# A change to a kernel

A Trainium2 kernel in Tile. Each change is traced through the code before it is run; then its result is given, and at the end why.

## The inputs

The reference program's inputs, by name, type and shape:

~~~text
x: float32 [6250, 128]
src: int32 [200000]
dst: int32 [200000]
edge_attr_128: float32 [200000, 128]
L0_gnn_W: float32 [128, 384]
L0_gnn_b: float32 [128]
L1_gnn_W1_l: float32 [128, 128]
L1_gnn_b1: float32 [128]
L1_gnn_W1_r: float32 [128, 128]
L1_gnn_W2_l: float32 [128, 128]
L1_gnn_b2: float32 [128]
L1_gnn_W2_r: float32 [128, 128]
~~~

## The kernel

This version passes the check below. Parts that the changes do not touch are left out, as marked.

~~~python
from contextlib import ExitStack
import concourse.bass as bass
import concourse.tile as tile
from concourse import mybir
from concourse._compat import with_exitstack
from concourse.expressions import smin
from concourse.masks import make_identity
F32 = mybir.dt.float32
F16 = mybir.dt.float16
BF16 = mybir.dt.bfloat16
F32R = mybir.dt.float32r
I32 = mybir.dt.int32
I16 = mybir.dt.int16
U8 = mybir.dt.uint8
# ... lines 15 to 18 left out
IN_ORDER = mybir.DependencyInfo(mybir.DependencyClass.NoSync, mybir.DependencyReason.DATA)
P = 128
D = 128
U = 8
EG = P * U
FBW = 448
CH = 4
PAD = 1 << 20
EPS = 1e-5
# ... lines 28 to 38 stand in the diff
RUN = 14
XB = 4
TAIL = 64
AHEAD = 2
FIRSTS = 4
HALF = 256
REGIONS = (
# ... lines 46 to 64 left out
def kernel_body(ctx: ExitStack, tc: tile.TileContext, x, srcl, dstl, edge, w0t, b0, w1l, b1, w1r, w2l, b2, w2r, out):
    nc = tc.nc
    N = x.shape[0]
    E = edge.shape[0]
    NB = -(-N // P)
    NP = NB * P
    NJ = -(-NB // NC3)
    G = srcl.shape[1] // U
    GU = G * U
    NR = len(REGIONS)
# ... lines 75 to 82 stand in the diff
        if i * RUN < GC:
            regions.append((i * RUN, min((i + 1) * RUN, GC) if i + 1 < NR else GC) + reg)
    stretches = []
    for g0, g1, *reg in regions:
        for g in range(g0, g1, reg[2]):
# ... lines 88 to 94 stand in the diff
    EARLY = NS - 6
# ... lines 96 to 110 stand in the diff
    begin_of = {place[k][0]: slot_of[k] for k in reversed(order)}
    unit_d = dram.tile([GU + 2], F32, name="unit_d")
    at_d = dram.tile([GU], F32, name="at_d")
    limits_d = dram.tile([3, NR], F32, name="limits_d")
    x1_d = dram.tile([NP, D], F32, name="x1_d")
    gen = ctx.enter_context(tc.tile_pool(name="gen", bufs=1))
    trip_i = gen.tile([1, 1], I32, name="trip_i")
    fast = ExitStack()
    const = fast.enter_context(tc.tile_pool(name="const", bufs=1))
    small = fast.enter_context(tc.tile_pool(name="small", bufs=4))
    work = fast.enter_context(tc.tile_pool(name="work", bufs=2))
    keep = fast.enter_context(tc.tile_pool(name="keep", bufs=1))
    ident = const.tile([P, P], F32, name="ident")
    w_sb = [const.tile([P, 2 * D], F32, name=f"w{i}_sb") for i in range(3)]
    we_sb = const.tile([P, D], F32, name="we_sb")
    b_sb = [const.tile([P, D], F32, name=f"b{i}_sb") for i in range(3)]
    eps = const.tile([P, 1], F32, name="eps")
# ... lines 128 to 134 stand in the diff
    c_early = keep.tile([P, P, NJ], I32, name="c_early")
    build = ExitStack()
    lists = build.enter_context(tc.tile_pool(name="lists", bufs=1))
    p_e = lists.tile([P, GC, U, 2], F16, name="p_e")
    q_e = lists.tile([P, GC, U, 2], F16, name="q_e")
    w_e = lists.tile([P, GC, U, 2], I16, name="w_e")
    rel = lists.tile([P, G, U], F16, name="rel")
    at_i = lists.tile([1, places], I32, name="at_i")
# ... lines 143 to 150 stand in the diff
    setup = ExitStack()
    once = setup.enter_context(tc.tile_pool(name="setup", bufs=1))
    spsum = setup.enter_context(tc.tile_pool(name="spsum", bufs=1, space=bass.MemoryType.PSUM))
    unit = once.tile([1, G, U], F32, name="unit")
    at = once.tile([1, G, U], F32, name="at")
    room = once.tile([1, G, U], F32, name="room")
    far = once.tile([P, GU], F32, name="far")
    starts, seam, most = (once.tile([1, NS], F32, name=name) for name in ("starts", "seam", "most"))
    q_n = once.tile([P, GU], F16, name="q_n")
    p_n = once.tile([P, GU], F16, name="p_n")
    w_n = once.tile([P, GU], F16, name="w_n")
    shift = once.tile([P, EG + U], F16, name="shift")
    dst_i = once.tile([P, GU], I32, name="dst_i")
    src_i = once.tile([P, GU], I32, name="src_i")
    b_i = once.tile([P, GU], I32, name="b_i")
    j_i = once.tile([P, GU], I32, name="j_i")
# ... lines 167 to 172 left out
    for g0, g1, n, w, k, sw, win in regions:
# ... lines 174 to 183 left out
    for key, t in [*pick.items(), *pick_l.items()]:
# ... lines 185 to 193 left out
        whole = -(-unused // (P * n)) if key[1] == 0 else 0
        empty = -(-unused // (P * n))
        if key[1] == 0:
            nc.gpsimd.affine_select(
                out=t3, in_=t3, compare_op=ALU.is_equal, fill=0.0, base=0, pattern=[[e, P // e], [0, e]], channel_multiplier=-1
            )
            nc.gpsimd.memset(t3[:, :empty, :], 0.0)
        else:
            nc.gpsimd.affine_select(
                out=t3, in_=t3, compare_op=ALU.is_equal, fill=0.0, base=pad_p, pattern=[[0, P // e], [0, e]], channel_multiplier=-1
            )
            if empty < P // e:
                nc.gpsimd.memset(t3[:, empty:, :], 0.0)
    nc.gpsimd.memset(shift, 0.0)
    nc.gpsimd.affine_select(
# ... lines 209 to 214 stand in the diff
    for i, (wl, wr) in enumerate(((w1l, w1r), (w2l, w2r))):
        nc.scalar.dma_start(w_sb[i + 1][:, :D], wl)
        nc.scalar.dma_start(w_sb[i + 1][:, D:], wr)
    for i, b in enumerate((b0, b1, b2)):
        nc.scalar.dma_start(b_sb[i], bass.AP(tensor=b.tensor, offset=b.offset, ap=[[0, P], [1, D]]))
    by_u = lambda t: t.rearrange("p (u g) -> p g u", u=U)
    by_g = lambda t: t.rearrange("p (g u) -> p g u", u=U)
# ... lines 222 to 225 left out
    nc.vector.tensor_scalar(j_i, b_i, 171.0, None, op0=ALU.mult)
    nc.vector.tensor_scalar(j_i, j_i, 9, None, op0=ALU.arith_shift_right)
    nc.vector.scalar_tensor_tensor(by_u(w_n), by_g(j_i), -float(NC3), by_g(b_i), op0=ALU.mult, op1=ALU.add)
    d3 = dst_f.rearrange("p (g u) -> p g u", u=U)
    picked = spsum.tile([P, 2, 512], F32, name="picked")
    def firsts(k, g0, g1, n):
        full = min(g1, G - 1) if unused else g1
        if full > g0:
            nc.tensor.matmul(picked[:, k, g0:full], pick[n], d3[:, g0:full, 0], start=True, stop=True)
        if full < g1:
            nc.tensor.matmul(picked[:, k, full:g1], pick_l[n, 0], d3[:, full:g1, 0], start=True, stop=False)
            nc.tensor.matmul(picked[:, k, full:g1], pick_l[n, 1], d3[:, full:g1, pad_u], start=False, stop=True)
    runs = []
    for g0, g1, n in [r[:3] for r in regions]:
        if runs and runs[-1][2] == n:
            runs[-1] = (runs[-1][0], g1, n)
        else:
            runs.append((g0, g1, n))
    for g0, g1, n in runs:
        firsts(0, g0, g1, n)
    firsts(1, 0, G, U)
    nc.gpsimd.memset(eps, EPS)
    nc.vector.tensor_copy(first, picked[:, :, :G])
    lined = spsum.tile([1, U, 256], F32, name="lined")
    for t in range(U):
        nc.tensor.matmul(lined[:, t, :G], ident[:, 16 * t : 16 * t + 1], first[:, 0, :], start=True, stop=True)
    for k in range(0, U, 2):
        nc.scalar.copy(unit[:, :, k : k + 2].rearrange("o g t -> o t g"), lined[:, k : k + 2, :G])
    def from_first(to, k):
        nc.vector.tensor_tensor(
            to.rearrange("p (g u) -> p g u", u=U),
            d3,
            first[:, k, :].unsqueeze(2).to_broadcast([P, G, U]),
            op=ALU.subtract,
        )
    from_first(far, 0)
    nc.vector.scalar_tensor_tensor(far, far, float(NJ), j_i, op0=ALU.mult, op1=ALU.add)
    nc.vector.tensor_scalar(by_u(q_n), far.rearrange("p (g u) -> p g u", u=U), NONE, None, op0=ALU.min)
    for z, lay in ((p_n, p_e), (q_n, q_e), (w_n, w_e)):
        for s0 in range(0, U, 2):
            pt = spsum.tile([P, 2, 256], F32, name="pt", bufs=2)
# ... lines 267 to 272 left out
            to = lay[:, :, s0 : s0 + 2, :].rearrange("p g s t -> p s g t")
# ... lines 274 to 279 left out
    nc.vector.tensor_scalar(rel.rearrange("p g u -> p (g u)"), far, NONE, None, op0=ALU.min)
    si = 0
    while si < NS:
        g0, k = stretches[si][:2]
# ... lines 284 to 286 left out
        units = unit[:, g0 : g0 + m * k].rearrange("o (m j) u -> o m (j u)", j=k)
        nc.vector.tensor_copy(starts[:, si : si + m], units[:, :, 0])
        if si == 0:
            nc.vector.memset(starts[:, 0:1], 0.0)
        nc.vector.tensor_tensor(
            at[:, g0 : g0 + m * k].rearrange("o (m j) u -> o m (j u)", j=k),
            units,
            starts[:, si : si + m].unsqueeze(2).to_broadcast([1, m, k * U]),
            op=ALU.subtract,
# ... lines 296 to 302 stand in the diff
            flat(room)[:, g0 * U : g1 * U : n],
            0.0,
            float(NJ),
            op0=ALU.max,
            op1=ALU.mult,
        )
    for g, ng, n, w, k, sw, win in stretches[-2:]:
        nc.vector.tensor_scalar(at[:, g : g + ng], at[:, g : g + ng], float(regions[-1][5] - sw), None, op0=ALU.add)
    nc.vector.tensor_copy(first_i, unit[:, :, 0])
    nc.vector.memset(seam[:, 0:1], 0.0)
    nc.vector.tensor_tensor(seam[:, 1:], starts[:, 1:], starts[:, : NS - 1], op=ALU.subtract)
# ... lines 314 to 320 stand in the diff
    nc.sync.dma_start(unit_d[1 : GU + 1].unsqueeze(0), flat(unit))
    for end, u in ((0, 0), (GU + 1, GU - 1)):
        nc.sync.dma_start(unit_d[end : end + 1].unsqueeze(0), flat(unit)[:, u : u + 1])
    nc.sync.dma_start(at_d.unsqueeze(0), flat(at))
    nc.vector.memset(bad, 0.0)
    nc.vector.memset(worse, 0.0)
    nc.vector.tensor_scalar(
        bad[:, 1:2], starts[:, NS - 1 : NS], -1.0, float(NC * P - TAIL), op0=ALU.mult, op1=ALU.add
# ... lines 329 to 334 stand in the diff
        return normed_to_rows(xt, deviations(moments(xt)))
    def moments(xt):
        st = small.tile([P, 6], F32, name="st")
        nc.vector.bn_stats(st, xt)
        mv = small.tile([P, 2], F32, name="mv")
        nc.vector.bn_aggr(mv, st)
        return mv
    def deviations(mv):
        rstd = small.tile([P, 2], F32, name="rstd")
        nc.scalar.activation(rstd[:, 0:1], mv[:, 1:2], AF.Sqrt, bias=eps, scale=1.0)
        return mv, rstd
    def normed_to_rows(xt, pair):
        mv, rstd = pair
        nc.vector.reciprocal(rstd[:, 0:1], rstd[:, 0:1])
        nc.vector.scalar_tensor_tensor(rstd[:, 1:2], mv[:, 0:1], -1.0, rstd[:, 0:1], op0=ALU.mult, op1=ALU.mult)
# ... lines 350 to 373 stand in the diff
        nc.sync.dma_start(xt[:n, :], x[b * P : b * P + n, :])
        return xt
    edges = build.enter_context(tc.tile_pool(name="edges", bufs=5))
    zeroed = build.enter_context(tc.tile_pool(name="zeroed", bufs=1))
    rings = build.enter_context(tc.tile_pool(name="rings", bufs=1))
    hots = build.enter_context(tc.tile_pool(name="hots", bufs=3))
    HP = U * WINMAX + P - WINMAX
    HP += HP % 2
    padded = [zeroed.tile([P, HP], F32, name=f"hot{i}") for i in range(3)]
    ring_of = {}
    for i in (1, 2, 3, 4):
        if i == 1:
            end_ring = rings.tile([P, ENDS[1] * NJ], I32, name="end_ring")
        else:
            ring_of[(NS - i) % 3] = rings.tile([P, SWMAX * NJ], I32, name=f"ring{i}")
    for t in [ring_of[0], *padded, ring_of[1], ring_of[2], end_ring]:
        nc.gpsimd.memset(t.bitcast(F32), 0.0)
    bpsum = build.enter_context(tc.tile_pool(name="bpsum", bufs=2, space=bass.MemoryType.PSUM))
# ... lines 392 to 395 left out
    def group_values(ap, engine, most):
        _, values = nc.values_load_multi_w_load_instructions(
# ... lines 398 to 400 left out
    def onehots(to, index, n, m):
        nc.vector.tensor_tensor(
            to.rearrange("p t (c two) -> p t c two", two=2),
            iota[:, :m].rearrange("p (c two) -> p c two", two=2).unsqueeze(1).to_broadcast([P, n, m // 2, 2]),
            index.unsqueeze(2).to_broadcast([P, n, m // 2, 2]),
            op=ALU.is_equal,
        )
    def weigh(hot, g, m):
        pairs = hot.rearrange("p t (c two) -> p t c two", two=2)
        nc.vector.tensor_tensor(
            pairs, pairs, w_e[:, g].bitcast(BF16).unsqueeze(2).to_broadcast([P, U, m // 2, 2]), op=ALU.mult
        )
    def carries():
# ... lines 414 to 421 stand in the diff
            nc.vector.tensor_tensor(
                carry[:, 1 + i * half : 1 + (i + 1) * half],
                flat_q[:, T1 - 1 + i * half : T1 - 1 + (i + 1) * half],
                pu[:, :half].unsqueeze(2).to_broadcast([P, half, 2]),
                op=ALU.subtract,
            )
            if i == 0:
                nc.vector.tensor_tensor(
                    carry[:, 0:1],
                    flat_q[:, T1 - 2 : T1 - 1],
# ... lines 432 to 437 stand in the diff
        e = edges.tile([P, U, D], F32, name="edge_t")
        at_e = min(g * EG, E - EG)
        nc.sync.dma_start(e, edge[at_e : at_e + EG, :].rearrange("(p u) f -> p u f", u=U))
        hot = padded[g % len(padded)]
        nc.vector.tensor_tensor(
            hot[:, : U * win].rearrange("p (u w) -> p u w", w=win),
            iota[:, :win].unsqueeze(1).to_broadcast([P, U, win]),
            rel[:, g, :].unsqueeze(2).to_broadcast([P, U, win]),
            op=ALU.is_equal,
        )
        ps = bpsum.tile([P, 512], F32, name="pe", bufs=2)
        for u in range(U):
            behind = yield
            mm = nc.tensor.matmul(ps[:, :P], e[:, u, :], hot[:, u * win : u * win + P], start=u == 0, stop=u == U - 1)
            if behind is not None:
                tc.add_manual_dep(mm.ins, behind.name, IN_ORDER, reason="in turn with the counts")
        if g % FIRSTS == 0:
            bases[:] = group_values(first_i[0:1, g : min(g + FIRSTS, G)], ET.DVE, N - 1)
        to = aggE[:, bass.ds(bases[g % FIRSTS], win)]
# ... lines 457 to 475 left out
    def load_chunk(i):
        if i * XB >= NB:
            return
        xc = edges.tile([P, XB, D], F32, name="x_c", bufs=2)
        b0, b1 = i * XB, min((i + 1) * XB, NB)
        whole = b1 if last == P or b1 < NB else b1 - 1
        if whole < b1:
            nc.gpsimd.memset(xc[:, whole - b0, :], 0.0)
            nc.sync.dma_start(xc[:last, whole - b0, :], x[whole * P :, :])
        if whole > b0:
            nc.sync.dma_start(xc[:, : whole - b0, :], x[b0 * P : whole * P, :].rearrange("(b p) f -> p b f", p=P))
        chunks[i] = xc
    def first_layer(b):
        if b % XB == 1:
# ... lines 490 to 496 stand in the diff
    before = None
    counted = None
    writes = []
    block = 0
    for i in range(2):
        load_chunk(i)
    for si, (g0, ng, n, w, k, sw, win) in enumerate(stretches):
        nq = NJ * w
        ring = ring_of[si % 3] if si < NS - 1 else end_ring
        wide_write = sw if si < NS - 1 else TAIL
        if before is not None and n > 1:
            v = value(seam_i[0:1, si : si + 1], ET.Pool, (SWMAX - 1) * NJ)
            nc.gpsimd.tensor_copy(ring[:, :NJ], before[:, bass.ds(v, NJ)])
# ... lines 510 to 515 stand in the diff
            sq = hots.tile([P, U, NQ + NQ % 2], BF16, name="sq")
            onehots(sq[:, :, :even], q_e[:, g], U, even)
            if nq < P and n > 1:
                weigh(sq[:, :, :even], g, even)
            else:
                weigh(sp, g, P)
            here = at_i[0:1, place_of(g) : place_of(g) + U // n]
            if n > 1:
                to_put = group_values(here, ET.Activation, (sw - w) * NJ)
                to_add = group_values(here, ET.Pool, (sw - w) * NJ)
            elif g == g0:
                of_stretch = at_i[0:1, place_of(g) : place_of(g) + ng * U]
                to_put = group_values(of_stretch, ET.Activation, (sw - w) * NJ)
# ... lines 529 to 537 left out
            for j in range(0, len(live), 2):
                units = live[j : j + 2]
                pu = bpsum.tile([P, 2 * HALF], F32, name="pu", bufs=6)
                for i, t0 in enumerate(units):
                    for t in range(t0, t0 + n):
                        mm = nc.tensor.matmul(
# ... lines 544 to 549 left out
                    if n == 1:
                        slot = t0 + 1 if t0 != live[0] else 1
                        for j0, (sp_b, t) in enumerate(last_tiles):
                            mm = nc.tensor.matmul(
# ... lines 554 to 565 left out
                for i, t0 in enumerate(units):
# ... lines 567 to 569 left out
                    to = ring[:, bass.ds(to_add[t0 // n], NJ)]
                    add = nc.gpsimd.tensor_tensor(to, to, fore[:, i, :], op=ALU.add)
# ... lines 572 to 581 left out
            if g % 3 == 1 and block < NB:
                writes.append(first_layer(block))
# ... lines 584 to 586 left out
        else:
            begin = value(first_i[0:1, g0 : g0 + 1], ET.Pool, N - 1) * NJ
        write = nc.gpsimd.dma_start(counts_d[:, bass.ds(begin, wide_write * NJ)], ring[:, : wide_write * NJ])
        if si >= EARLY:
            tc.declare_no_dep(write.ins, group="early", reason="it begins behind the first block, or all is computed again")
            tc.add_to_no_dep_group("behind", write.ins)
        if si == EARLY - 1:
            tc.add_to_no_dep_group("early", load_counts(nc.gpsimd, c_early, 0).ins)
        before = ring
    assert block == NB and summed == GU and not writes
# ... lines 597 to 609 stand in the diff
            return
# ... lines 611 to 628 stand in the diff
        kind, p0, p1, engine = PIECES[q]
# ... lines 630 to 635 stand in the diff
        else:
            two = c4[:, 2 * p0 : 2 * p1, :, 2].rearrange("p (j two) d -> p j d two", two=2)
        wide[i, q] = t
        return copy(t[:, : p1 - p0], two)
    def split(g, on_pool=False):
        k0, k1 = g * SPLIT, min((g + 1) * SPLIT, NB)
        high = terms[:, k0:k1, :D]
        above = nc.scalar.copy(high, feats[:, k0:k1, :])
        engine = nc.gpsimd if on_pool else nc.vector
        below = engine.tensor_tensor(
            terms[:, k0:k1, D : 2 * D], feats[:, k0:k1, :], high.bitcast(F32), op=ALU.subtract
        )
        return above, below
# ... lines 649 to 655 stand in the diff
        at_t, at_w = ((40, 44) if begins else (38, 44)) if to_last == 1 else ((24, 32) if begins else (20, 28))
        dense = hT = None
# ... lines 658 to 663 stand in the diff
                next(chain, None)
                widen(i + 1, 3)
                widen(i + 1, 4)
                next(chain, None)
                fetch_own(i + 2)
                fetch_x(i + 2)
            for q, (to, piece) in enumerate(((i + 1, 5), (i + 2, 0), (i + 2, 1), (i + 2, 2))):
                if s == begin_of[q + 1]:
                    if q == 0:
# ... lines 673 to 678 stand in the diff
                if s == at_t:
                    hT, mm = transposed(h, psum.tile([P, P], F32, name="pt"))
# ... lines 681 to 687 stand in the diff
                tc.add_manual_dep(mm.ins, dense.ins.name, IN_ORDER, reason="when its operand should be there")
# ... lines 689 to 697 stand in the diff
        chains[i] = after(i)
# ... lines 699 to 706 stand in the diff
        y = work.tile([P, D], F32, name="y", bufs=3)
        nc.vector.tensor_reduce(y, ps[:, : NK * D].rearrange("p (k f) -> p f k", k=NK), AX.X, ALU.add)
        if layer == 0:
# ... lines 710 to 738 stand in the diff
            tests.append(all_right())
        elif at > 2:
            next(tests[1], None)
        xt = xts.pop(i)
        nc.vector.scalar_tensor_tensor(xt, y, 0.0, xt, op0=ALU.max, op1=ALU.add)
# ... lines 744 to 755 stand in the diff
        nexts = aggE[:, 2 * GU : 3 * GU].bitcast(I32)
        later(nc.gpsimd.memset(nexts[P - 32 :, GU - U :], PAD))
        later(nc.gpsimd.dma_start(nexts[: P - 1, :], dstl[1:, :]))
        later(nc.gpsimd.dma_start(nexts[P - 1 :, : GU - U], dstl[0:1, U:]))
        if unused:
            first_of_last = bass.AP(
                tensor=dstl.tensor, offset=dstl.offset + pad_p * GU + (G - 1) * U, ap=[[0, 1], [1, 1]]
            )
            later(nc.gpsimd.dma_start(nexts[P - 1 :, GU - 2 * U : GU - 2 * U + 1], first_of_last))
        RU = RUN * U
        assert NR * RU == GU
        rows = late.tile([NR, 5, RU], F32, name="rows")
        for i in range(3):
            later(nc.gpsimd.dma_start(rows[:, i], unit_d[i : i + GU].rearrange("(r e) -> r e", e=RU)))
        later(nc.gpsimd.dma_start(rows[:, 3], at_d.rearrange("(r e) -> r e", e=RU)))
# ... lines 771 to 779 left out
        for i, (g0, g1, n, w, k, sw, win) in enumerate(regions):
# ... lines 781 to 793 left out
        if unused:
            tail = dst[:, GU - U :]
# ... lines 796 to 803 left out
        wide = small.tile([P, NR], F32, name="wide", bufs=1)
# ... lines 805 to 841 left out
    def all_right():
# ... lines 843 to 846 left out
        for k, op in ((0, ALU.max), (1, ALU.add)):
            pf = psum.tile([P, P], F32, name="pf", tag="pt")
            nc.tensor.transpose(pf[:1, :], highest[:, k : k + 1], ident)
            nc.vector.tensor_reduce(bad[:, 4 + k : 5 + k], pf[:1, :], AX.X, op)
        nc.vector.tensor_scalar(bad[:, 5:6], bad[:, 5:6], float(E), None, op0=ALU.not_equal)
        nc.vector.tensor_scalar(bad, bad, 0.5, None, op0=ALU.is_gt)
        again = small.tile([1, 1], F32, name="again")
        nc.vector.tensor_reduce(again, bad, AX.X, ALU.max)
        again_i = small.tile([1, 1], I32, name="again_i")
        nc.vector.tensor_copy(again_i, again)
        yield
        again_d = dram.tile([1, 1], I32, name="again_d")
        nc.sync.dma_start(again_d, again_i)
        nc.sync.dma_start(trip_i, again_d)
    def highest_count(c):
        tops = c.bitcast(U8).rearrange("p d (j b) -> p (d j) b", b=4)[:, :, 3]
# ... lines 863 to 878 stand in the diff
        fetch_x(i)
    turns = {}
    def in_turn(engine, to):
        if engine in turns:
            tc.add_manual_dep(to.ins, turns[engine], IN_ORDER, reason="in the order in which TensorE asks for them")
        turns[engine] = to.ins.name
    for kind, q in FIRST_STEPS:
        if kind == "split":
            above, below = split(q)
            in_turn("ACT", above)
# ... lines 889 to 896 stand in the diff
        neighbours(i)
# ... lines 898 to 903 stand in the diff
        general(tc, tables, x, srcl, dstl, edge, w0t, b0, w1l, b1, w1r, w2l, b2, w2r, out)
def general(tc, tables, x, srcl, dstl, edge, w0t, b0, w1l, b1, w1r, w2l, b2, w2r, out):
    nc = tc.nc
    N = x.shape[0]
    E = edge.shape[0]
    NB = -(-N // P)
    NP = NB * P
    G = srcl.shape[1] // U
    NFB = -(-NP // FBW)
    NW = max(NP, NFB * FBW)
    chunks = [(c, min(CH, NB - c)) for c in range(0, NB, CH)]
    last = N - (NB - 1) * P
    with ExitStack() as ctx:
        const = ctx.enter_context(tc.tile_pool(name="gconst", bufs=1))
        keep = ctx.enter_context(tc.tile_pool(name="gkeep", bufs=1))
        small = ctx.enter_context(tc.tile_pool(name="gsmall", bufs=3))
        work = ctx.enter_context(tc.tile_pool(name="gwork", bufs=2))
        psum = ctx.enter_context(tc.tile_pool(name="gpsum", bufs=2, space=bass.MemoryType.PSUM))
        edges = ctx.enter_context(tc.tile_pool(name="gedges", bufs=2))
        hots = ctx.enter_context(tc.tile_pool(name="ghots", bufs=2))
        x_sb = keep.tile([P, NB, D], F32, name="x_sb")
        hT = keep.tile([P, NP], F32, name="hT_all")
        aggS = keep.tile([P, NW], F32, name="aggS")
        aggE = keep.tile([P, NW], F32, name="aggE_all")
# ... lines 928 to 938 left out
        ident = const.tile([P, P], F32, name="gident")
# ... lines 940 to 944 left out
        iota = const.tile([P, FBW], F32, name="giota")
        nc.gpsimd.iota(iota, pattern=[[1, FBW]], base=1, channel_multiplier=0, allow_small_or_imprecise_dtypes=True)
# ... lines 947 to 957 left out
        def keep_rows(h, c, n, table):
            nc.scalar.dma_start(table[c * P : (c + n) * P, :].rearrange("(b p) f -> p b f", p=P), h[:, :n, :])
            pt = psum.tile([P, CH * P], F32, name="gpt", tag="pt")
# ... lines 961 to 994 left out
        def sums(table, first):
            with tc.For_i(0, G, 1) as g:
                idx = small.tile([P, U], I32, name="idx")
                nc.vector.tensor_copy(idx, src_sb[:, bass.ds(g * U, U)])
                at = small.tile([P, U], F32, name="gat")
                nc.vector.tensor_copy(at, rel[:, bass.ds(g * U, U)])
                m = edges.tile([P, U, D], F32, name="msg", tag="msg")
                for u in range(U):
                    nc.gpsimd.indirect_dma_start(
                        out=m[:, u, :],
                        out_offset=None,
                        in_=table[:, :],
                        in_offset=bass.IndirectOffsetOnAxis(ap=idx[:, u : u + 1], axis=0),
# ... lines 1008 to 1015 left out
                for k in range(NFB):
# ... lines 1017 to 1020 left out
                    for u in range(U):
                        hot = hots.tile([P, FBW], F32, name="hotk", tag="hot")
# ... lines 1023 to 1027 left out
                    for acc, ps in [(a, q) for (_, a, _), q in zip(msgs, pss)] + ([(deg, pd)] if first else []):
                        to = acc[:, k * FBW : (k + 1) * FBW]
# ... lines 1030 to 1033 left out
        for c, n in chunks:
            at = slice(c * P, (c + n) * P)
# ... lines 1036 to 1046 left out
        def sage(c, n, wl, wr, bias):
            at = slice(c * P, (c + n) * P)
# ... lines 1049 to 1059 left out
        for c, n in chunks:
            add_relu(c, n, sage(c, n, "w2l", "w2r", "b2"))
            full = n if c + n < NB or last == P else n - 1
# ... lines 1063 to 1068 left out
def kernel(x, src, dst, edge_attr_128, L0_gnn_W, L0_gnn_b, L1_gnn_W1_l, L1_gnn_b1, L1_gnn_W1_r, L1_gnn_W2_l, L1_gnn_b2, L1_gnn_W2_r):
# ... lines 1070 to 1076 left out
    at = starts[:, None] + np.arange(EG)
# ... lines 1078 to 1106 left out
~~~

## The check

Each version is built for the chip and then run in the instruction-level simulator with its race detector on. The run must end, and the outputs must be finite and agree with the reference within bounds. A version can fail by a data race, a semaphore race, a deadlock, NaN or inf, wrong values, a read of memory that it has not written, or a refusal by the build. The simulator fills memory that was never written with NaN and refuses most reads of bytes that still belong to an earlier tile. Tile gives a tile its slot at its first write; tiles of one tag take their slots in the order in which the code first writes them, while other ready work may be reordered; a deadlock over slots is found when the kernel is built.

## Change 1, to the kernel above

~~~diff
--- before.py
+++ after.py
@@ -28,11 +28,19 @@
 NK = 2
 NC3 = 3
 PIECES = (("pair", 0, 4, 1), ("pair", 4, 8, 0), ("pair", 8, 12, 1), ("pair", 12, 17, 1), ("third", 0, 4, 0), ("third", 4, 8, 1))
+GC = 184
+GT = 183
+LISTS = ((1466, 1484), (1483, 1501), (1499, 1518), (1517, 1535), (1533, 1550), (1549, 1563))
+BT = 3
+ROWS = 3
+TESTS = 12
+AT_ROWS, AT_SUMS, AT_CHAIN = 28, 24, 25
+FROM = 4
 FIRST_STEPS = (
     (0, 0), ("split", 0), ("split", 1), ("split", 2), (0, 1), (0, 2), (0, 3), ("split", 3), ("split", 4), (0, 4), (0, 5),
     ("split", 5), ("split", 6), (1, 0), (1, 1), (1, 2),
 )
-WIDE = 5
+WIDE = 4
 WIDES = (5, 6)
 SPLIT = 8
 NONE = 2047.0
@@ -75,8 +83,14 @@
     last = N - (NB - 1) * P
     unused = G * EG - E
     assert unused % U == 0
-    GC = G
-    NC = NB
+    NT = len(LISTS)
+    NC = NB - NT
+    NX = G - GT
+    live_in_last = U - unused // P
+    NE = sum(t1 - t0 for t0, t1 in LISTS)
+    NL = (NX - 1) * U + live_in_last
+    assert LISTS[-1][1] == GT * U + NL and LISTS[0][0] > GT * U
+    CU = GC * U
     win_of = lambda g: REGIONS[min(g // RUN, NR - 1)][4]
     regions = []
     for i, reg in enumerate(REGIONS):
@@ -88,7 +102,7 @@
             stretches.append((g, min(reg[2], g1 - g), *reg))
     size_of = [n for _, ng, n, *_ in stretches for _ in range(ng)]
     place_of = lambda g: sum(U // n for n in size_of[:g])
-    places = place_of(G)
+    places = place_of(GC)
     g, ng, *reg = stretches.pop()
     stretches += [(g, ng - 1, *reg[:3], ENDS[0], reg[4]), (g + ng - 1, 1, *reg[:3], ENDS[1], reg[4])]
     NS = len(stretches)
@@ -96,15 +110,19 @@
     dram = ctx.enter_context(tc.tile_pool(name="dram", bufs=1, space=bass.MemoryType.DRAM))
     counts_d = dram.tile([P, (NP + SWMAX) * NJ], I32, name="counts_d")
     r_d = [dram.tile([NP, D], F32, name=f"r{i}_d") for i in range(3)]
+    rows_d = [dram.tile([NP, D], F32, name=f"rows{i}_d") for i in range(3)]
     TW = NK * D + 2
     assert NB == NC3 * (NJ - 1) + 1 and NJ % 2 == 1
     place = {}
     for q, (kind, p0, p1, _) in enumerate(PIECES):
+        these = {}
         for p in range(p0, p1):
             for two in range(2):
                 k = NC3 * p + two if kind == "pair" else NC3 * (2 * p + two) + 2
                 if k < NB:
-                    place[k] = (q, p - p0, two)
+                    these[k] = (q, p - p0, two)
+        for k in sorted(these, key=lambda k: k < NC):
+            place[k] = these[k]
     order = list(place)
     assert sorted(order) == list(range(NB))
     slot_of = {k: s for s, k in enumerate(order)}
@@ -128,7 +146,10 @@
     rdeg = const.tile([P, NB], F32, name="rdeg")
     deg = const.tile([P, NB], F32, name="deg")
     worse = const.tile([P, 8], F32, name="worse")
-    bad = const.tile([1, 8], F32, name="bad")
+    bad = const.tile([1, 8 + 2 * NT + 1], F32, name="bad")
+    slot_e = const.tile([P, NE], F16, name="slot_e")
+    row_i = const.tile([P, NL], I32, name="row_i")
+    iota_p = const.tile([P, P], F16, name="iota_p")
     first = const.tile([P, 2, G], F32, name="first")
     feats = keep.tile([P, NB, D], F32, name="feats")
     aggE = keep.tile([P, NP + WINMAX], F32, name="aggE")
@@ -143,8 +164,9 @@
     first_i = lists.tile([1, G], I32, name="first_i")
     G1 = next(g for g, _, n, *_ in stretches if n == 1)
     T1 = G1 * U
-    carry = lists.tile([P, GU - T1 + 1, 2], F16, name="carry")
-    steps = lists.tile([1, GU - T1], F32, name="steps")
+    carry = lists.tile([P, CU - T1 + 1, 2], F16, name="carry")
+    steps = lists.tile([1, CU - T1], F32, name="steps")
+    listed = lists.tile([U * NX, 2, P], F32, name="listed")
     seam_i = lists.tile([1, NS], I32, name="seam_i")
     NQ = max(w for _, _, _, w, *_ in regions) * NJ
     iota = lists.tile([P, NQ + NQ % 2], F16, name="iota")
@@ -209,6 +231,7 @@
         out=shift, in_=shift, compare_op=ALU.not_equal, fill=1.0, base=-(U - 1), pattern=[[1, EG + U]], channel_multiplier=-U
     )
     nc.gpsimd.iota(iota, pattern=[[1, NQ + NQ % 2]], base=0, channel_multiplier=0, allow_small_or_imprecise_dtypes=True)
+    nc.gpsimd.iota(iota_p, pattern=[[1, P]], base=0, channel_multiplier=0, allow_small_or_imprecise_dtypes=True)
     nc.scalar.dma_start(w_sb[0][:, :D], w0t[D : 2 * D, :])
     nc.scalar.dma_start(w_sb[0][:, D:], w0t[:D, :])
     nc.scalar.dma_start(we_sb, w0t[2 * D :, :])
@@ -296,7 +319,8 @@
         )
         si += m
     flat = lambda t: t.rearrange("o g u -> o (g u)")
-    nc.vector.tensor_tensor(room, at, room, op=ALU.min)
+    nc.vector.memset(at[:, GC:], 0.0)
+    nc.vector.tensor_tensor(room[:, :GC], at[:, :GC], room[:, :GC], op=ALU.min)
     for g0, g1, n in runs:
         nc.vector.tensor_scalar(
             at_i[:, place_of(g0) : place_of(g1 - 1) + U // n],
@@ -314,7 +338,7 @@
     nc.vector.tensor_tensor(seam[:, 1:], seam[:, 1:], most[:, : NS - 1], op=ALU.min)
     nc.vector.tensor_scalar(seam, seam, 0.0, float(NJ), op0=ALU.max, op1=ALU.mult)
     nc.vector.tensor_copy(seam_i, seam)
-    nc.vector.tensor_tensor(steps, flat(unit)[:, T1:], flat(unit)[:, T1 - 1 : GU - 1], op=ALU.subtract)
+    nc.vector.tensor_tensor(steps, flat(unit)[:, T1:CU], flat(unit)[:, T1 - 1 : CU - 1], op=ALU.subtract)
     nc.vector.tensor_scalar(
         steps, steps, float(max(r[3] for r in regions)), float(NJ), op0=ALU.min, op1=ALU.mult
     )
@@ -329,6 +353,16 @@
     )
     nc.vector.tensor_scalar(
         bad[:, 3:4], starts[:, EARLY : EARLY + 1], -1.0, float((max(order[:AHEAD]) + 1) * P), op0=ALU.mult, op1=ALU.add
+    )
+    for j, (t0, t1) in enumerate(LISTS):
+        b = NC + j
+        nc.vector.tensor_scalar(bad[:, 8 + j : 9 + j], flat(unit)[:, t0 : t0 + 1], float(1 - b * P), None, op0=ALU.add)
+        if j + 1 < NT:
+            nc.vector.tensor_scalar(
+                bad[:, 8 + NT + j : 9 + NT + j], flat(unit)[:, t1 : t1 + 1], -1.0, float((b + 1) * P), op0=ALU.mult, op1=ALU.add
+            )
+    nc.vector.tensor_scalar(
+        bad[:, 7 + 2 * NT : 8 + 2 * NT], unit[:, GC, 0:1], -1.0, float(NC * P), op0=ALU.mult, op1=ALU.add
     )
     setup.close()
     def normed(xt):
@@ -350,24 +384,27 @@
         h = work.tile([P, D], F32, name="h")
         nc.scalar.activation(h, xt, AF.Relu, bias=rstd[:, 1:2], scale=rstd[:, 0:1])
         return h
-    def products(layer, b, h, pt, pz, queue):
+    def products(layer, b, h, pt, pz):
         hT, _ = transposed(h, pt)
-        _, write = times_weights(layer, b, hT, pz, queue)
+        _, write = times_weights(layer, b, hT, pz)
         return write
     def transposed(h, pt):
         mm = nc.tensor.transpose(pt, h, ident)
         hT = work.tile([P, P], F32, name="hT")
         nc.scalar.copy(hT, pt)
         return hT, mm
-    def times_weights(layer, b, hT, pz, queue):
+    def times_weights(layer, b, hT, pz):
         at = slice(b * P, (b + 1) * P)
         mm = nc.tensor.matmul(pz, hT, w_sb[layer], start=True, stop=True)
         nc.scalar.copy(feats[:, slot_of[b], :], pz[:, :D])
         r = work.tile([P, D], F32, name="r", bufs=3)
         nc.vector.tensor_tensor(r, pz[:, D:], b_sb[layer], op=ALU.add)
-        return mm, lambda: queue.dma_start(r_d[layer][at, :], r)
+        def write():
+            nc.scalar.dma_start(rows_d[layer][at, :], feats[:, slot_of[b], :])
+            nc.sync.dma_start(r_d[layer][at, :], r)
+        return mm, write
     def load_x(b):
-        xt = work.tile([P, D], F32, name="xt", bufs=4)
+        xt = work.tile([P, D], F32, name="xt", bufs=5)
         n = P if b + 1 < NB else last
         if n < P:
             nc.gpsimd.memset(xt, 0.0)
@@ -414,8 +451,8 @@
         ones = small.tile([1, P], F32, name="ones", bufs=1)
         nc.vector.memset(ones, 1.0)
         flat_q = q_e.rearrange("p g u two -> p (g u) two")
-        half = (GU - T1) // 2
-        assert half <= 512 and 2 * half == GU - T1
+        half = (CU - T1) // 2
+        assert half <= 512 and 2 * half == CU - T1
         for i in range(2):
             pu = bpsum.tile([P, 2 * HALF], F32, name="pu", bufs=6)
             nc.tensor.matmul(pu[:, :half], ones, steps[:, i * half : (i + 1) * half], start=True, stop=True)
@@ -432,6 +469,27 @@
                     pu[:, 0:1].unsqueeze(2).to_broadcast([P, 1, 2]),
                     op=ALU.subtract,
                 )
+    def list_load(s):
+        for k, a in enumerate((srcl, dstl)):
+            at_s = bass.AP(tensor=a.tensor, offset=a.offset + P // U * s * GU + GT * U, ap=[[U, NX], [GU, P // U], [1, U]])
+            nc.sync.dma_start(listed.bitcast(I32)[s * NX : (s + 1) * NX, k].rearrange("g (a u) -> g a u", u=U), at_s)
+    def list_rows():
+        nc.vector.tensor_copy(listed, listed.bitcast(I32))
+        pu = bpsum.tile([P, 2 * HALF], F32, name="pu", bufs=6)
+        for k in range(2):
+            nc.tensor.transpose(pu[:, k * HALF : k * HALF + U * NX], listed[:, k], ident[: U * NX, : U * NX])
+        by_s = lambda k: pu[:, k * HALF : k * HALF + U * NX].rearrange("p (s g) -> p g s", g=NX)
+        slot = small.tile([P, NL], F32, name="slot", bufs=1)
+        full = (NX - 1) * U
+        for to, k in ((row_i, 0), (slot, 1)):
+            nc.vector.tensor_copy(to[:, :full].rearrange("p (g s) -> p g s", s=U), by_s(k)[:, : NX - 1, :])
+            nc.vector.tensor_copy(to[:, full:], by_s(k)[:, NX - 1, U - live_in_last :])
+        e = 0
+        for j, (t0, t1) in enumerate(LISTS):
+            nc.vector.tensor_scalar(
+                slot_e[:, e : e + t1 - t0], slot[:, t0 - GT * U : t1 - GT * U], -float((NC + j) * P), NONE, op0=ALU.add, op1=ALU.min
+            )
+            e += t1 - t0
     bases = []
     def edge_sums(g):
         win = win_of(g)
@@ -490,7 +548,7 @@
             load_chunk(b // XB + 1)
         h = normed(chunks[b // XB][:, b % XB, :])
         pu = bpsum.tile([P, 2 * HALF], F32, name="pu", bufs=6)
-        return products(0, b, h, pu[:, :P], pu[:, P : P + 2 * D], nc.sync)
+        return products(0, b, h, pu[:, :P], pu[:, P : P + 2 * D])
     share = lambda n: {4: 1.0, 2: 1.1, 1: 1.1}[n]
     shares = sum(share(n) * ng for _, ng, n, *_ in stretches)
     spent = 0.0
@@ -510,6 +568,10 @@
         for g in range(g0, g0 + ng):
             if g == RUN:
                 carries()
+            if RUN < g <= RUN + U:
+                list_load(g - RUN - 1)
+            if g == 2 * RUN:
+                list_rows()
             sp = hots.tile([P, U, P], BF16, name="sp")
             onehots(sp, p_e[:, g], U, P)
             even = nq + nq % 2
@@ -597,13 +659,18 @@
     build.close()
     late = fast.enter_context(tc.tile_pool(name="late", bufs=1, reuse_waits="tile"))
     terms = late.tile([P, NB, TW], F32R, name="terms")
-    loads = fast.enter_context(tc.tile_pool(name="loads", bufs=3, reuse_waits="tile"))
+    loads = fast.enter_context(tc.tile_pool(name="loads", bufs=2, reuse_waits="tile"))
     wides = [
         fast.enter_context(tc.tile_pool(name=f"wides{i}", bufs=n, reuse_waits="tile")) for i, n in enumerate(WIDES)
     ]
+    tail = fast.enter_context(tc.tile_pool(name="tail", bufs=2, reuse_waits="tile"))
+    tws = [tail.tile([P, BT, TW], F32R, name=f"tw{i}", bufs=1) for i in range(2)]
     psum = fast.enter_context(tc.tile_pool(name="psum", bufs=2, space=bass.MemoryType.PSUM))
     nc.vector.memset(terms[:, :, NK * D :].bitcast(F32), 1.0)
-    blocks = [(layer, b) for layer in range(3) for b in order]
+    for tw in tws:
+        nc.vector.memset(tw[:, :, NK * D :].bitcast(F32), 1.0)
+    dense_order = [b for b in order if b < NC]
+    blocks = [(layer, b) for layer in range(3) for b in dense_order]
     loaded, wide, own, sums, chains, waiting = {}, {}, {}, {}, {}, []
     def fetch(i):
         if i >= len(blocks):
@@ -611,18 +678,20 @@
         if i == 0:
             loaded[i] = c_early
             return
-        c = loads.tile([P, P, NJ], I32, name="c")
+        c = loads.tile([P, P, NJ], I32, name="c") if i % 3 else c_early
         load = load_counts(nc.sync, c, blocks[i][1])
         if i < AHEAD:
             tc.declare_no_dep(load.ins, group="behind", reason="they begin behind these blocks, or all is computed again")
         loaded[i] = c
     def fetch_own(i):
-        if i >= len(blocks):
+        if isinstance(i, int) and i >= len(blocks):
             return
-        layer, b = blocks[i]
-        r = work.tile([P, D], F32, name="own", bufs=3)
+        layer, b = block_of(i)
+        r = work.tile([P, D], F32, name="own", bufs=4)
         nc.sync.dma_start(r, r_d[layer][b * P : (b + 1) * P, :])
         own[i] = r
+    def block_of(i):
+        return blocks[i] if isinstance(i, int) else i
     def widen(i, q):
         if i >= len(blocks):
             return
@@ -630,6 +699,10 @@
         turn = (i * len(PIECES) + q) % sum(WIDES)
         t = wides[turn < WIDES[1]].tile([P, WIDE, P, 2], F32R, name="wide")
         copy = nc.vector.tensor_copy if engine else nc.scalar.copy
+        if p1 - p0 > WIDE:
+            alone[i] = tail.tile([P, P], F32R, name="alone")
+            copy(alone[i], loaded[i].bitcast(U8).rearrange("p d (j b) -> p j d b", b=4)[:, p1 - 1, :, 0])
+            p1 -= 1
         c4 = loaded[i].bitcast(U8).rearrange("p d (j b) -> p j d b", b=4)
         if kind == "pair":
             two = c4[:, p0:p1, :, :2]
@@ -649,7 +722,7 @@
     NG = -(-NB // SPLIT)
     def neighbours(i):
         layer, b = blocks[i]
-        begins, ends = b == order[0], b == order[-1]
+        begins, ends = b == dense_order[0], b == dense_order[-1]
         ps = psum.tile([P, 512], F32, name="ps", bufs=3)
         m = NK * D + 2 * (layer == 0)
         to_last = waiting_for(i - 1)
@@ -658,6 +731,10 @@
         chain = chains.pop(i - 1, iter(()))
         turn = ends and layer < 2
         for s, k in enumerate(order):
+            for event in events.pop((i, s), ()):
+                mm = event()
+                if mm is not None and dense is not None:
+                    tc.add_manual_dep(mm.ins, dense.ins.name, IN_ORDER, reason="in its turn among the dense products")
             if turn and s and s % SPLIT == 0 and s // SPLIT < NG - 1:
                 split(s // SPLIT - 1, on_pool=s // SPLIT % 2 == 0)
             if s == 0:
@@ -673,6 +750,8 @@
                         next(chain, None)
                     widen(to, piece)
                     if q == 0:
+                        if i + 1 == 2 * NC:
+                            highest_count(loaded[i + 1])
                         fetch(i + 4)
             if waiting and s in (at_t, at_w):
                 to, b_w, h = waiting[0]
@@ -681,7 +760,7 @@
                 else:
                     waiting.pop()
                     pz = psum.tile([P, 2 * D], F32, name="pz")
-                    mm, write = times_weights(to, b_w, hT, pz, nc.gpsimd)
+                    mm, write = times_weights(to, b_w, hT, pz)
                     write()
                     if begins:
                         split(NG - 1)
@@ -689,9 +768,8 @@
             if layer == 0 and s == 1:
                 nc.tensor.matmul(ps[:, :D], aggE[:, b * P : (b + 1) * P], we_sb, start=False, stop=False)
             q, p, two = place[k]
-            dense = nc.tensor.matmul(
-                ps[:, :m], wide[i, q][:, p, :, two], terms[:, s, :m], start=s == 0, stop=s == NB - 1
-            )
+            counts = wide[i, q][:, p, :, two] if p < WIDE else alone[i]
+            dense = nc.tensor.matmul(ps[:, :m], counts, terms[:, s, :m], start=s == 0, stop=s == NB - 1)
         if turn:
             split(NG - 2, on_pool=True)
         sums[i] = ps
@@ -699,8 +777,8 @@
     def waiting_for(i):
         return 1 + blocks[i][0] if i >= 0 else 0
     def after(i):
-        layer, b = blocks[i]
-        at = i % NB
+        layer, b = block_of(i)
+        at = i % NC if isinstance(i, int) else -1
         ps, r = sums.pop(i), own.pop(i)
         if layer == 0:
             nc.vector.tensor_copy(deg[:, b : b + 1], ps[:, NK * D : NK * D + 1])
@@ -710,29 +788,27 @@
             xt = xts.pop(i)
             nc.vector.tensor_tensor(y, y, r, op=ALU.add)
             nc.vector.scalar_tensor_tensor(xt, y, 0.0, xt, op0=ALU.max, op1=ALU.add)
-            kept[0] = nc.gpsimd.dma_start(x1_d[b * P : (b + 1) * P, :], xt)
+            nc.sync.dma_start(x1_d[b * P : (b + 1) * P, :], xt)
             mv = moments(xt)
             yield
             pair = deviations(mv)
             yield
-            next_layer(1, b, normed_to_rows(xt, pair))
-            if at == NB - 1:
+            next_layer(1, b, normed_to_rows(xt, pair), at < 0)
+            if at == NC - 1:
                 nc.vector.tensor_scalar(rdeg, deg, 1.0, None, op0=ALU.max)
                 nc.vector.reciprocal(rdeg, rdeg)
             yield
         add = nc.vector.scalar_tensor_tensor(y, y, rdeg[:, b : b + 1], r, op0=ALU.mult, op1=ALU.add)
         if layer == 1:
-            if at == 0:
+            if at == TESTS:
                 tests.append(windows_right())
             with tc.issue_after(add.ins):
-                if at == 0:
-                    highest_count(c_early)
-                elif at > 1:
+                if at > TESTS + 1:
                     next(tests[0], None)
             yield
             h = work.tile([P, D], F32, name="h")
             nc.scalar.activation(h, y, AF.Relu)
-            next_layer(2, b, h)
+            next_layer(2, b, h, at < 0)
             yield
             yield
         if at == 0:
@@ -744,12 +820,98 @@
         n = P if b + 1 < NB else last
         nc.scalar.dma_start(out[b * P : b * P + n, :], xt[:n, :])
         yield
-    def next_layer(layer, b, h):
-        waiting.append((layer, b, h))
-    kept = [None]
+    def next_layer(layer, b, h, listed):
+        (tail_waiting if listed else waiting).append((layer, b, h))
     def later(it):
-        tc.add_manual_dep(it.ins, kept[0].ins.name, IN_ORDER, reason="the first layer goes before the tests")
         return it
+    events, alone, tail_waiting, gathered, ready, tail_sums, tail_chain = {}, {}, [], {}, {}, {}, []
+    batches = []
+    e = 0
+    for j, (t0, t1) in enumerate(LISTS):
+        for t in range(t0, t1, BT):
+            n = min(BT, t1 - t)
+            batches.append((j, t - GT * U, e, n, t == t0, t + n == t1))
+            e += n
+    assert FROM + len(batches) < NC - 1
+    def gather(layer, m):
+        if m >= len(batches):
+            return
+        _, t, _, n, _, _ = batches[m]
+        rows = tail.tile([P, BT, D], F32, name="rows_t", bufs=ROWS)
+        for u in range(n):
+            nc.gpsimd.indirect_dma_start(
+                out=rows[:, u, :],
+                out_offset=None,
+                in_=rows_d[layer][:, :],
+                in_offset=bass.IndirectOffsetOnAxis(ap=row_i[:, t + u : t + u + 1], axis=0),
+            )
+        gathered[m] = rows
+    def prepare(layer, m):
+        _, _, e, n, _, _ = batches[m]
+        rows, tw = gathered.pop(m), tws[m % 2]
+        hot = tail.tile([P, BT, P], F32R, name="hot_t")
+        nc.scalar.copy(tw[:, :n, :D], rows[:, :n, :])
+        nc.vector.tensor_tensor(
+            hot[:, :n, :],
+            iota_p.unsqueeze(1).to_broadcast([P, n, P]),
+            slot_e[:, e : e + n].unsqueeze(2).to_broadcast([P, n, P]),
+            op=ALU.is_equal,
+        )
+        nc.vector.tensor_tensor(tw[:, :n, D : 2 * D], rows[:, :n, :], tw[:, :n, :D].bitcast(F32), op=ALU.subtract)
+        ready[m] = hot, tw
+        gather(layer, m + ROWS)
+    def sum_rows(layer, m):
+        j, _, _, n, begins, ends = batches[m]
+        width = NK * D + 2 * (layer == 0)
+        hot, tw = ready.pop(m)
+        if begins:
+            tail_sums[0] = psum.tile([P, 512], F32, name="ps_t", bufs=1)
+        ps = tail_sums[0]
+        first_mm = None
+        for u in range(n):
+            mm = nc.tensor.matmul(ps[:, :width], hot[:, u, :], tw[:, u, :width], start=begins and u == 0, stop=ends and u == n - 1)
+            first_mm = first_mm or mm
+            if layer == 0 and begins and u == 0:
+                b = NC + j
+                nc.tensor.matmul(ps[:, :D], aggE[:, b * P : (b + 1) * P], we_sb, start=False, stop=False)
+        if ends:
+            sums[layer, NC + j] = ps
+            tail_chain.append(after((layer, NC + j)))
+        return first_mm
+    def go_on(ends):
+        next(tail_chain[0], None)
+        if ends:
+            tail_chain.pop()
+    def turn_rows():
+        to, b, h = tail_waiting[0]
+        hT, mm = transposed(h, psum.tile([P, P], F32, name="pt"))
+        tail_waiting[0] = to, b, hT
+        return mm
+    def rows_times_weights():
+        to, b, hT = tail_waiting.pop()
+        mm, write = times_weights(to, b, hT, psum.tile([P, 2 * D], F32, name="pz"))
+        write()
+        return mm
+    def at_step(i, s, event):
+        events.setdefault((i + s // NB, s % NB), []).append(event)
+    for layer in range(3):
+        d0 = layer * NC
+        for m in range(ROWS):
+            at_step(d0 + 1, 0, lambda layer=layer, m=m: gather(layer, m))
+        for m, (j, _, _, _, begins, ends) in enumerate(batches):
+            i = d0 + FROM + m
+            at_step(i - 1, AT_ROWS, lambda layer=layer, m=m: prepare(layer, m))
+            at_step(i, AT_SUMS, lambda layer=layer, m=m: sum_rows(layer, m))
+            if begins:
+                at_step(i, 2, lambda key=(layer, NC + j): fetch_own(key))
+                at_step(i, 2, lambda key=(layer, NC + j): fetch_x(key))
+            if ends:
+                for k in range(3):
+                    at_step(i, AT_CHAIN + 5 * k, lambda k=k: go_on(k == 2))
+                if layer < 2:
+                    at_t, at_w = ((20, 28), (38, 44))[layer == 0]
+                    at_step(i, AT_CHAIN + at_t, turn_rows)
+                    at_step(i, AT_CHAIN + at_w, rows_times_weights)
     def windows_right():
         dst, far = aggE[:, :GU], aggE[:, GU : 2 * GU]
         later(nc.gpsimd.dma_start(dst.bitcast(I32), dstl))
@@ -863,16 +1025,16 @@
         nc.vector.tensor_reduce(worse[:, 7:8], tops, AX.X, ALU.max)
     xts = {}
     def fetch_x(i):
-        if i >= len(blocks):
+        if isinstance(i, int) and i >= len(blocks):
             return
-        layer, b = blocks[i]
+        layer, b = block_of(i)
         if layer == 0:
             xts[i] = load_x(b)
         elif layer == 2:
-            xts[i] = work.tile([P, D], F32, name="xt", bufs=4)
+            xts[i] = work.tile([P, D], F32, name="xt", bufs=5)
             nc.sync.dma_start(xts[i], x1_d[b * P : (b + 1) * P, :])
     tests = []
-    for i in range(4):
+    for i in range(3):
         fetch(i)
     for i in range(2):
         fetch_own(i)
@@ -889,8 +1051,9 @@
             in_turn("DVE", below)
         else:
             in_turn("DVE" if PIECES[q][3] else "ACT", widen(kind, q))
+    fetch(3)
     for i, (layer, _) in enumerate(blocks):
-        if layer == 2 and i % NB == NB - 8:
+        if layer == 2 and i % NC == NC - 8:
             trip = nc.values_load(
                 trip_i[0:1, 0:1], min_val=0, max_val=1, skip_runtime_bounds_check_because="it is 0 or 1"
             )
@@ -898,6 +1061,7 @@
         loaded.pop(i)
     for _ in chains.pop(len(blocks) - 1):
         pass
+    assert not events and not tail_waiting and not tail_chain
     fast.close()
     tables = [dram.tile([NP, D], F32, name=f"table{i}") for i in range(3)]
     with tc.If(trip > 0):
~~~

### Trace

1. Hunks in order.
 - Constants: GC=184, GT=183, LISTS for six blocks, batch size BT=3, WIDE 5 to 4.
 - NC=NB-NT. NX, NE, NL and CU are new, and `places` now counts GC groups.
 - DRAM `rows_d` is new, and `place` is reordered inside a piece.
 - const gains `slot_e`, `row_i`, `iota_p` and a wider `bad`. lists gains `listed`, and `carry`/`steps` shrink to CU.
 - Setup: an iota for `iota_p`, a memset of `at[:, GC:]`, `room` cut to GC, and new `bad` columns read from `unit`.
 - `times_weights` writes two DRAM tables; xt gets bufs=5.
 - `list_load` and `list_rows` are new and are called inside the stretch loop.
 - Pools: loads 2, a new tail pool, and `ps_t` in PSUM. `dense_order` is new, and every third load goes to `c_early`.
 - Events, gather, prepare, sum_rows and the tail chain are added. The tests move to block 12, and the manual order in `later` goes.

2. Sizes. PIECES gives pairs p<17 and thirds p<8, so NJ=17, NB=49, NC=43. `NR * RU == GU` with 14 regions gives G=196, GU=1568. NX=13. LISTS[-1][1]=1563=1464+NL gives NL=99, so live_in_last=3. NE=18+18+19+18+17+14=104. Batches are 6+6+7+6+6+5=36, and FROM+36=40 is below 42. The asserts hold.

3. `place` order. `sorted(these, key=lambda k: k < NC)` puts the tail blocks first within a piece. Piece 0 holds k up to 10, so order[0] is still 0 and `c_early` with block 0 agrees. Closed.

4. `listed`. Does every partition get written? `list_load(g - RUN - 1)` runs for g=15..22, s=0..7, and writes partitions 13s..13s+12 for both k. That is 104 rows before `list_rows` at g=28. Partition g, element a*8+u is row 16s+a of group 183+g, which is 128 consecutive edges. The transpose gives 104 columns, and `by_s` orders them (g s). The last group takes s=5..7, three columns. Row 183's sources come from the same array. Closed.

5. PSUM banks late: ps 3, pt 2 (pf shares its tag), pz 2, ps_t 1, together 8. Each is one bank: [P,512] F32 is 2 KiB, and pz is 1 KiB padded to a bank. It fits exactly. In `sum_rows`, `start` is set on the first matmul of a block only. The aggE matmul after it has start=False, and the Trainium skill's PSUM page says such a write adds where the bits are set, which they are after that first matmul. Closed.

6. SBUF late. WIDE 5 to 4 over 11 slots returns 11 KiB, and one `c` less returns 8.5 KiB. The tail pool takes about 6 KiB (tws), 1 (alone), 3 (hot_t) and 4.5 (rows_t). Growth is nil.

7. `alone`. Piece 3 has p1-p0=5>4, so p=4 (pair index 16) is copied to `alone[i]`. Its block is k=48 with two=0, and byte 0 is selected. The matmul takes `alone[i]` when p is not below WIDE. But reordering puts tail blocks first; is p still p-p0? `these[k]` holds the position unchanged. Closed.

8. Gathers. `rows_d[layer]` is written by `nc.scalar.dma_start` and read by `indirect_dma_start` on another queue. Both are Tile-tracked DRAM tiles, so the wait on completion is generated. `prepare` pops `gathered[m]` before `gather(layer, m + ROWS)`, so three slots hold. The first three gathers of a layer sit at block d0+1, s=0. The previous layer's last batch ended at block 39 of that layer. Does the previous layer's tail write `rows_d` first? Chain at 39, step 24+44=68, lands in block 40. The dense write of the last block (42) comes through `waiting` in block d0, before d0+1. Closed.

9. Now the setup with GC below G. `regions.append((i * RUN, min((i + 1) * RUN, GC) if i + 1 < NR else GC) + reg)`: i=0 gives (0,14), i=6 gives (84,98), i=13 gives (182,184). `runs` merges regions of equal n, so its last g1 is 184.

10. Question: who writes `picked[:, 0, 184:196]`? `for g0, g1, n in runs: firsts(0, g0, g1, n)` calls `firsts`, where full=min(184,195)=184, so the last matmul covers columns up to 183. `firsts(1, 0, G, U)` writes k=1, full=195 plus column 195, all in the second bank. No other line writes `picked` before the copy. In the old code GC=G=196, and the last run reached 196 through `pick_l`.

11. Next comes `nc.vector.tensor_copy(first, picked[:, :, :G])`, which reads k=0, columns 0..195. Columns 184..195 of the first bank were never written. `spsum` is the first PSUM pool opened in the printed code, so nothing earlier fills those bytes either. A start flag clears only bits, as the Trainium skill's PSUM page says, so it supplies no data.

12. Does anything make those columns harmless? `lined` takes `first[:, 0, :]` in full and `unit` is copied for all G. `from_first(far, 0)` subtracts all G, so `rel` for groups 184..195 depends on them. `first_i` copies `unit[:, :, 0]` for all groups, and `edge_sums` loads it for each g, since the edges still run to GT and beyond. Some of the new `bad` columns read `flat(unit)` at 1483, 1499, 1533 and 1550, all above 1472. Thus the values are needed, and no fill precedes them. The added `memset(at[:, GC:], 0.0)` repairs `at` only.

13. Other places, briefly. `room[:, :GC]` and `at[:, :GC]` match the written parts. `steps` up to CU=1472 reads unit columns below 1472, which are written. The dropped order in `later` touches only scheduling: aggE's layer 0 reads precede the test writes, and Tile tracks them.

14. Weighing. The read of twelve never-written PSUM columns stands in setup, unconditional and before any dense work, on every schedule. NaN further on would follow from the same read. The build checks traced above close. Forecast: the run stops at the copy of `picked` into `first` as a read of unwritten memory, with NaN as the nearest alternative label.

Verdict before the run: it reads memory that it has not written, or goes out of bounds (chance of passing: 6 in 100).

### Result

The version read memory that it had not written, or went out of bounds.

~~~text
RuntimeError: Attempt to read data for psum tensor picked_227 (id: 1) accessed memory that's partially uninitialized
~~~

## Trying a fix

Steps 10 and 11 found this fault: `picked_227` is `picked`, partially uninitialized in columns 184 to 195 of k=0. Later code needs those firsts, so the repair must compute them. Stretching only the last matmul run to `G` leaves the `at_i` loop over `runs` at `GC`.

~~~diff
--- before.py
+++ after.py
@@ -266,5 +266,5 @@
             runs.append((g0, g1, n))
     for g0, g1, n in runs:
-        firsts(0, g0, g1, n)
+        firsts(0, g0, g1 if g1 < GC else G, n)
     firsts(1, 0, G, U)
     nc.gpsimd.memset(eps, EPS)
~~~

The last run again covers columns up to 194 with `pick[n]` and column 195 with `pick_l`, as in the passing kernel, so the copy into `first` reads written data only. No tile grows. `pick_l` likely still has the last region's size. The remaining risk is a second fault behind this stop: the new gathers, the tail sums, the reuse of `c_early` or the left-out test lines. The traced parts close, so passing is more likely than not. Chance of passing: 70 in 100.

The patched version passed the check.

The pass confirms that the copy into `first` now reads written columns and that no check stops on a second fault. The result does not say whether the general path was taken, and a chip was not run. The patch cures the fault: real first slots are computed, with no added order and no part of the change given up. A separate `firsts` call from `GC` to `G` would also do. That `pick_l` has the last region's size was a guess at left-out lines; the pass supports it, because the patched last run looks up `pick_l[n, 0]` and `pick_l[n, 1]` for that size.

## Why change 1 failed

The deciding rule is that every element a copy reads must have been written; it comes from the check. Before the change `GC = G` kept the runs and the full-width read equal. A chip could be harmed: the Trainium skill's PSUM page says that nothing resets the data within a process, so leftovers could reach `unit` and `first_i`, an offset into `aggE`. Whether the tests in `bad` would then trigger the general path was not run.

The trace in hindsight. The forecast of the failure was right. Step 10 decided it, with steps 11 and 12 showing the full-width read and its users.

Step 8 is false in one number: "step 24+44=68". `AT_CHAIN` is 25, so it is 25+44 = 69, which is step 20 of block 40; its conclusion stands. Step 4 is false in "Partition g": with slice s the partition is 13s+g. Its "Row 183" should read group 183, since `srcl` is read by 128 rows.

Step 12's claim that `rel` depends on the unwritten columns is not supported. After `from_first(far, 0)` the code turns `far` into `far * NJ + j_i`, and lines 274 to 279, which stand before `rel` is set, are left out. They likely refill `far` from `first[:, 1, :]`, which was written in full. The other users in step 12 suffice.

Recounted and correct: `NE` = 104, 36 batches, `NL` = 99, eight PSUM banks, twelve unwritten columns. Step 13's word on `room` rests partly on left-out lines. The pass of the patched version settles, for the simulator, that `listed`, the gathers, the PSUM banks and `alone` raise no race, unwritten read or refusal. It does not by itself settle their values, since the general path computes the outputs again when a test in `bad` fires.

To carry over. When a change shortens a list of ranges such as `regions`, recount every loop built from it against each buffer that is still read to the old full width, here `picked[:, :, :G]`.
